# Causal attention, then two windowed-attention layers with gated MLPs, over eight sequences

A Trainium2 kernel in raw Bass, and a series of changes to it. Each change is traced through the code, then its result is given.

The kernel runs two streams of ticks: A is a causal attention block for one sequence, F is two windowed-attention layers with gated MLPs for a sequence whose A part is finished. `ALONE_A` runs sequence 0 through A, the loop `pe.Fori(0, SEQS - 1)` runs A of sequence `i + 1` beside F of sequence `i` in the order of `MERGED`, and `ALONE_F` finishes the last sequence. A uses PSUM banks 0 to 2 and F uses banks 3 to 7. The engines are ordered only by semaphores, whose targets `after(s, rnd, n)` grow with the round. In A, each head's score maxima go to `negm`, are split into bf16 parts and are packed with the queries; in F, each score bank first receives the `band` mask and the score matmuls then accumulate onto it.

## The inputs

The reference program's inputs, by name, type and shape:

~~~text
L0_attn_x: float32 [8, 512, 128]
L0_attn_Wqkv: float32 [384, 128]
L0_attn_Wo: float32 [128, 128]
L0_attn_log_xi: float32 [16]
L0_attn_pi_gate_logit: float32 [16]
L0_attn_e_gate_logit: float32 [16]
L0_ffn_wqkv: float32 [2, 128, 1536]
L0_ffn_q_scale: float32 [2, 64]
L0_ffn_k_scale: float32 [2, 64]
L0_ffn_wo: float32 [2, 512, 128]
L0_ffn_ln_g: float32 [2, 128]
L0_ffn_ln_b: float32 [2, 128]
L0_ffn_w1: float32 [2, 128, 682]
L0_ffn_b1: float32 [2, 682]
L0_ffn_w2: float32 [2, 341, 128]
L0_ffn_b2: float32 [2, 128]
~~~

## The kernel

This version passes the check below. Parts that the changes do not touch are left out, as marked.

~~~python
from contextlib import ExitStack
import concourse.bass as bass
from concourse import mybir
F32 = mybir.dt.float32
BF16 = mybir.dt.bfloat16
I32 = mybir.dt.int32
ALU = mybir.AluOpType
ACT = mybir.ActivationFunctionType
AX = mybir.AxisListType
P = 128
SEQS, TOK, DM = 8, 512, 128
NT = TOK // P
AH, AD = 16, 8
PAIRS = AH // 2
LAYERS, FH, FD = 2, 8, 64
CH = FH // 2
WIN = 64
HID = int(DM * 4 * 2 / 3)
HCH = [(j * P, min(P, HID - j * P)) for j in range((HID + P - 1) // P)]
LNS = 2 + LAYERS
Q_PARTS, K_PARTS = (0, 0, 1, 1, 0, 2), (0, 1, 0, 1, 2, 0)
DECAY_ROW = len(Q_PARTS) * AD
MAX_ROW = DECAY_ROW + 6
K_SCORE, K_SHIFTED = MAX_ROW, MAX_ROW + 3
RSQRT_MAGIC = 0x5F3759DF
NEWTON = 3
RSQRT_STEPS = 2 + 3 * NEWTON
SECTION = {0: (0, 512), 1: (512, 384), 3: (896, 128), 2: (1024, 256)}
PT_COLS = 1280
PASS = [((0,), 0, 512), ((1, 3), 512, 512), ((2,), 1024, 256)]
GROUP = 4
GROUPS = AH // GROUP
ST_UNITS = len(PASS) * GROUP
A_SPREAD = 7
A_PROJ = 9
A_S = A_PROJ + 13
S_SLOTS = [slot for h in (0, 1, 4, 5, 8, 9, 12, 13)
           for slot in (((h, 3, 0),), ((h, 2, 0), (h, 0, 384)), ((h + 2, 3, 0),),
                        ((h + 2, 2, 0), (h + 2, 0, 384)), ((h, 1, 0), (h + 2, 1, 256)))]
SLOTS_PAIR = len(S_SLOTS) // PAIRS
S_MAXIMA = [7 * (n // SLOTS_PAIR) + (1, 3, 4, 6, 7)[n % SLOTS_PAIR] for n in range(len(S_SLOTS))]
A_MAXT = A_S + len(S_SLOTS) + 1
A_ST = A_MAXT + 5
A_TAIL = A_ST + GROUPS * ST_UNITS
A_TICKS = A_TAIL + 17
F_RSQRT, F_QKT, F_ATT = 11, 13, 18
F_WO = F_ATT + 13
F_LN = F_WO + 2
F_MLP = F_LN + 7
F_LAYER = F_MLP + 7
F_TICKS = LAYERS * F_LAYER + 3
A_PACE = ((0, 0.98), (A_PROJ, 0.98), (A_PROJ + 7, 2.77), (A_S + 1, 0.8), (A_MAXT, 1.0), (A_ST + 1, 1.18),
          (A_TAIL + 1, 0.98), (A_TAIL + 8, 0.98))
F_PACE = (((0, 1.22), (1, 1.82), (13, 1.22), (F_ATT, 2.55), (F_WO, 1.95), (F_WO + 1, 1.22), (F_MLP, 1.95), (F_MLP + 2, 1.22)),
          ((0, 1.22), (1, 1.82), (13, 1.22), (F_ATT, 2.55), (F_WO, 1.95), (F_WO + 1, 1.22), (F_MLP, 1.95), (F_MLP + 2, 1.22)))
A_UNTIL = 0.94
def merged():
    def times(paces, ticks, until):
        share = [w for k in range(ticks) for w in [[w for first, w in paces if first <= k][-1]]]
        return [until * sum(share[:k]) / sum(share) for k in range(ticks)]
    layers = [(F_LAYER * l + first, w) for l in range(LAYERS) for first, w in F_PACE[l]]
    at = [(t, "A", k) for k, t in enumerate(times(A_PACE, A_TICKS, A_UNTIL))]
    at += [(t, "F", k) for k, t in enumerate(times(layers, F_TICKS, 1.0))]
    return [(who, k) for _, who, k in sorted(at)]
def build(nc, x, consts, a_w, a_vec, f_w, f_vec, out):
    (ident_d, causal_d, band_d, posfreq_d, pos_d, sign_d, rope_d) = consts
    (awqk_d, awv_d, awo_d) = a_w
    (pi_gate_d, log_xi_d, e_gate_d) = a_vec
    (wqkv_d, wo_d, w1_d, w2_d) = f_w
    (qkscale_d, ln_gb_d, b1_d, b2_d) = f_vec
    with ExitStack() as ctx:
        def sb(name, shape, dt=F32):
            return ctx.enter_context(nc.sbuf_tensor(name, shape, dt))
        ident = sb("ident", [P, P])
        ident_b = sb("ident_b", [P, P], BF16)
        causal = sb("causal", [P, 2, P], BF16)
        band = sb("band", [P, 2, P], BF16)
        mean_w = sb("mean_w", [P, P])
        awqk = sb("awqk", [P, 4, P])
        awv = sb("awv", [P, P])
        awo = sb("awo", [P, P])
        wqkv = sb("wqkv", [P, LAYERS, 3 * CH * P])
        wo = sb("wo", [P, LAYERS, CH, P])
        w1 = sb("w1", [P, LAYERS, 2 * HID])
        w2 = sb("w2", [P, LAYERS, len(HCH), P])
        ln_gb = sb("ln_gb", [P, LAYERS, 2])
        b1 = sb("b1", [P, LAYERS, 2, len(HCH)])
        b2 = sb("b2", [P, LAYERS])
        a_rot = sb("a_rot", [P, 4, TOK])
        f_rot = sb("f_rot", [P, LAYERS, 4, NT, FD])
        qkscale = sb("qkscale", [P, LAYERS, 2, FD])
        gate = sb("gate", [P, 4])
        sign = sb("sign", [P, 1])
        dec = sb("dec", [AH, 8])
        x_in = sb("x_in", [P, NT, DM])
        xT = sb("xT", [P, TOK])
# ... lines 97 to 103 left out
        kP = sb("kP", [P, PAIRS, TOK], BF16)
        negm = sb("negm", [P, NT, 2, PAIRS])
        negm_r = sb("negm_r", [P, NT, 2, PAIRS])
        negm_p = sb("negm_p", [P, NT, 2, 3, PAIRS], BF16)
        mT = sb("mT", [2 * 3 * PAIRS, TOK], BF16)
        vA = sb("vA", [P, NT, AH, 32])
        pT = sb("pT", [P, GROUP, PT_COLS])
        oP = sb("oP", [P, TOK])
        rl = sb("rl", [P, 2, NT, GROUP])
        oN = sb("oN", [P, NT, AH, AD])
        oA = sb("oA", [P, TOK])
        x1T = sb("x1T", [P, TOK])
# ... lines 116 to 128 left out
        oT = r[:, 0:CH, :]
        gel = r[:, 0:len(HCH), :]
        hid = r[:, len(HCH):2 * len(HCH), :]
        rope = r[:, 0:2, :].rearrange("p a (b t d) -> p (a b) t d", t=NT, d=FD)
        causal_f = r[:, 2, 0:2 * P].rearrange("p (a k) -> p a k", a=2)
        band_f = r[:, 3, 0:2 * P].rearrange("p (a k) -> p a k", a=2)
        qT = sb("qT", [P, CH, TOK])
        kT = sb("kT", [P, CH, WIN + TOK])
        v_own = sb("v_own", [P, NT, FH, FD + 1])
        v_cross = sb("v_cross", [P, NT, FH, FD + 1])
# ... lines 139 to 143 left out
        ps = ctx.enter_context(nc.psum_tensor("ps", [P, 8, 512], F32))
        F_BANKS = 5
        def fbank(n):
            return ps[:, 3 + n % F_BANKS, :]
        per_round = {}
        def sem(name, per):
            s = ctx.enter_context(nc.semaphore(name))
            per_round[id(s)] = per
            return s
        def after(s, rnd, n):
            return rnd * per_round[id(s)] + n
        const_in = sem("const_in", 0)
        const_ready = sem("const_ready", 0)
# ... lines 157 to 265 left out
        def ring_bank(what):
            return ps[:, ring_at[what] % 2, :]
        MERGED = merged()
        ALONE_A = [("A", k) for k in range(A_TICKS)]
        ALONE_F = [("F", k) for k in range(F_TICKS)]
        N_CONST = 16 * (16 + 6 * LAYERS)
# ... lines 272 to 299 left out
            def pack(i):
                for side, (dst, order) in enumerate(((qP, Q_PARTS), (kP, K_PARTS))):
                    sp.wait_ge(a_lo, after(a_lo, i, side + 1))
                    sp.wait_ge(a_mid, after(a_mid, i, side + 1))
                    sp.wait_ge(a_hi, after(a_hi, i, side + 1))
                    for par in range(2):
                        for seg, p3 in enumerate(order):
                            row = 64 * par + AD * seg
                            sp.dma_start(dst[row:row + AD, :, :],
                                         part[64 * par:64 * par + 64, side, p3, :]).then_inc(a_packed, 16)
            def pack_max(i):
                sp.wait_ge(a_maxT_sb, after(a_maxT_sb, i, 1))
                for par in range(2):
                    row = 64 * par + MAX_ROW
                    sp.dma_start(qP[row:row + 3, :, :], mT[3 * PAIRS * par:3 * PAIRS * (par + 1), :]).then_inc(a_max_in, 16)
# ... lines 315 to 322 left out
        def _(pool):
# ... lines 324 to 328 left out
            pool.memset(vA[:, :, :, AD:AD + 1], 1.0).then_inc(const_ready, 1)
            def layers(k, i):
                l, k = divmod(k, F_LAYER)
                lay = i * LAYERS + l
# ... lines 333 to 352 left out
        def _(act):
# ... lines 354 to 363 left out
            def attention(k, i):
# ... lines 365 to 373 left out
                if k == A_PROJ + 3:
                    act.wait_ge(a_proj, after(a_proj, i, 5))
                    act.copy(vA[:, :, :, 0:AD], ps[:, 2, :].rearrange("p (t h d) -> p t h d", t=NT, h=AH)).then_inc(a_v, 1)
                if k == A_PROJ + 4:
                    act.wait_ge(a_rest, after(a_rest, i, 1))
# ... lines 379 to 405 left out
                if k == A_TAIL + 12:
                    act.wait_ge(a_ln_cent, after(a_ln_cent, i, 2))
                    act.activation(sq[:], xf[:], ACT.Square).then_inc(a_ln_sq, 1)
            def layers(k, i):
                l, k = divmod(k, F_LAYER)
                lay = i * LAYERS + l
# ... lines 412 to 474 left out
        def _(dve):
            pd = pre_dve
            cnt = [0]
            def link(ins):
                cnt[0] += 1
                ins.then_inc(pd, 1)
                dve.wait_ge(pd, cnt[0])
# ... lines 482 to 484 left out
            link(dve.tensor_copy(causal[:], causal_f))
            link(dve.tensor_copy(band[:], band_f))
            for l in range(LAYERS):
                for k in range(2):
                    sc = qkscale[:, l, k, :].unsqueeze(1).broadcast_to([P, NT, FD])
# ... lines 490 to 499 left out
            TWO_PI = 6.283185307179586
# ... lines 501 to 520 left out
            link(dve.tensor_tensor(dec[:, 6:7], dec[:, 5:6], dec[:, 2:3], ALU.mult))
            cpos, rest = prod[0:AH, 2, :], prod[0:AH, 3, :]
            for side, sgn in ((0, -1.0), (1, 1.0)):
                link(dve.tensor_scalar(cpos, prod[0:AH, 1, :], dec[:, 6:7], sgn, ALU.mult, ALU.mult))
                link(dve.tensor_copy(part[0:AH, side, 0, :], cpos))
                link(dve.tensor_tensor(rest, cpos, part[0:AH, side, 0, :], ALU.subtract))
                link(dve.tensor_copy(part[0:AH, side, 1, :], rest))
                link(dve.tensor_tensor(part[0:AH, side, 2, :], rest, part[0:AH, side, 1, :], ALU.subtract))
            dve.wait_ge(pre_act, 4)
            link(dve.tensor_copy(a_rot[:, 2, :], a_rot[:, 0, :]))
# ... lines 531 to 536 left out
            def a_products(i, units):
                for u in units:
                    dve.wait_ge(a_proj, after(a_proj, i, u + 1))
                    dve.tensor_tensor(prod[:, u, :], ps[:, (u + 1) % 3, :], a_rot[:, u, :], ALU.mult).then_inc(a_prod, 1)
            def a_rotated(i, side):
                dve.wait_ge(a_prod, after(a_prod, i, 2 * side + 2))
                dve.tensor_tensor(rot[:, side, :], prod[:, 2 * side, :], prod[:, 2 * side + 1, :], ALU.add).then_inc(a_rot_sum, 1)
            def a_remainder(i, side):
                dve.wait_ge(a_hi, after(a_hi, i, side + 1))
                dve.tensor_tensor(rot[:, side, :], rot[:, side, :], part[:, side, 0, :], ALU.subtract).then_inc(a_rest, 1)
            def a_lowest(i, side):
                dve.wait_ge(a_mid, after(a_mid, i, side + 1))
                dve.tensor_tensor(part[:, side, 2, :], rot[:, side, :], part[:, side, 1, :], ALU.subtract).then_inc(a_lo, 1)
            def attention(k, i, first):
                for n, (t0, src, dst) in enumerate(((0, xT, xn), (A_TAIL + 8, x1T, xf))):
                    if k == t0 + 3:
                        dve.wait_ge(a_ln_mean, after(a_ln_mean, i, n + 1))
                        if n and not first:
                            dve.wait_ge(f_mid, after(f_mid, (i - 1) * LAYERS, 1))
                        dve.tensor_tensor(dst[:], src[:], ps[:, 1, :], ALU.subtract).then_inc(a_ln_cent, 1)
                    if k == t0 + 6:
                        dve.wait_ge(a_ln_var, after(a_ln_var, i, n + 1))
                        dve.tensor_scalar(rstd[:, 0, :], ps[:, 1, 0:NT], 1e-5, None, ALU.add).then_inc(a_ln_rsqrt, 1)
                        rsqrt(dve, rstd[:, 1, :], rstd[:, 0, :], rstd[:, 2, :], a_ln_rsqrt, i, n * RSQRT_STEPS)
                    if k == t0 + 8:
                        dve.wait_ge(a_ln_spread, after(a_ln_spread, i, n + 1))
                        dve.wait_ge(a_ln_sq, after(a_ln_sq, i, n + 1))
                        dve.tensor_tensor(dst[:], dst[:], ps[:, 0, :], ALU.mult).then_inc(a_ln_out, 1)
                if k == A_PROJ + 1:
                    a_products(i, (0, 1))
                    a_rotated(i, 0)
                    a_products(i, (2,))
                if k == A_PROJ + 3:
                    a_remainder(i, 0)
                    a_products(i, (3,))
                    a_rotated(i, 1)
                if k == A_PROJ + 5:
                    a_lowest(i, 0)
                    a_remainder(i, 1)
                if k == A_PROJ + 7:
                    a_lowest(i, 1)
                if A_S <= k < A_S + len(S_SLOTS):
                    n = k - A_S
                    bank = ps[:, n % 3, :]
                    h = S_SLOTS[n][0][0]
                    dve.wait_ge(a_s, after(a_s, i, n + 1))
                    if n % SLOTS_PAIR == SLOTS_PAIR - 1:
                        dve.tensor_reduce(negm[:, 1, h % 2, h // 2:h // 2 + 2], bank.rearrange("p (a k) -> p a k", a=2), AX.X,
                                          ALU.max, negate=True).then_inc(a_max, 1)
                    else:
                        for h, t, off in S_SLOTS[n]:
                            dve.tensor_reduce(negm[:, t, h % 2, h // 2:h // 2 + 1], bank[:, off:off + P * (t + 1)], AX.X,
                                              ALU.max, negate=True).then_inc(a_max, 1)
                if k == A_MAXT - 1:
                    dve.wait_ge(a_max, after(a_max, i, S_MAXIMA[-1]))
                    dve.tensor_copy(negm_p[:, :, :, 0, :], negm[:]).then_inc(a_maxparts, 1)
                    dve.wait_ge(a_maxparts, after(a_maxparts, i, 1))
                    dve.tensor_tensor(negm_r[:], negm[:], negm_p[:, :, :, 0, :], ALU.subtract).then_inc(a_maxparts, 1)
                    dve.wait_ge(a_maxparts, after(a_maxparts, i, 2))
                    dve.tensor_copy(negm_p[:, :, :, 1, :], negm_r[:]).then_inc(a_maxparts, 1)
                    dve.wait_ge(a_maxparts, after(a_maxparts, i, 3))
                    dve.tensor_tensor(negm_p[:, :, :, 2, :], negm_r[:], negm_p[:, :, :, 1, :], ALU.subtract).then_inc(a_maxparts, 1)
                g, n = divmod(k - A_ST, ST_UNITS)
                if n == 5 and 1 <= g <= GROUPS:
                    g -= 1
                    dve.wait_ge(a_oT, after(a_oT, i, g + 1))
                    acc = ring_bank(("oT", g)).rearrange("p (t h d) -> p t h d", t=NT, h=GROUP)
                    dve.reciprocal(rl[:, g % 2], acc[:, :, :, AD]).then_inc(a_rl, 1)
                    dve.wait_ge(a_rl, after(a_rl, i, g + 1))
                    dve.tensor_tensor(oN[:, :, GROUP * g:GROUP * (g + 1), :], acc[:, :, :, 0:AD],
                                      rl[:, g % 2].unsqueeze(3).broadcast_to([P, NT, GROUP, AD]), ALU.mult).then_inc(a_norm, 1)
                if k == A_TAIL + 9:
                    dve.wait_ge(a_y, after(a_y, i, 1))
                    if not first:
                        dve.wait_ge(res_kept, after(res_kept, i - 1, 1))
                    dve.tensor_tensor(x1T[:], xT[:], ps[:, 0, :], ALU.add).then_inc(a_x1, 1)
            def shift(src):
                dve.tensor_copy(hT[0:64, :], src[0:64, :]).then_inc(f_shift, 1)
                dve.tensor_copy(hT[64:P, 1:TOK], src[64:P, 0:TOK - 1]).then_inc(f_shift, 1)
            def layers(k, i):
                l, k = divmod(k, F_LAYER)
                lay = i * LAYERS + l
                if l == LAYERS:
                    if k == 0:
                        dve.wait_ge(f_next, after(f_next, lay - 1, 1))
                        dve.wait_ge(res_kept, after(res_kept, i, 1))
                        dve.tensor_tensor(mid[:], cur[:], res[:], ALU.add).then_inc(y_sum, 1)
                    return
                src = xf if l == 0 else cur
                if k == 0:
# ... lines 627 to 635 left out
                if 3 <= k < 3 + 2 * NT:
# ... lines 637 to 639 left out
                    dve.tensor_reduce(ss[:, 0, u, :], sqf[:, u % 2, :].rearrange("p (h d) -> p h d", h=FH),
                                      AX.X, ALU.add).then_inc(f_ss, 1)
                    if u >= 2:
                        dve.wait_ge(f_rope, after(f_rope, lay, u - 1))
# ... lines 644 to 657 left out
                if F_RSQRT < k <= F_RSQRT + NT:
# ... lines 659 to 662 left out
                    dve.tensor_tensor(rv, rv, ss[:, 1, u, :].unsqueeze(2).broadcast_to([P, FH, FD]),
                                      ALU.mult).then_inc(f_unit_v, 1)
                v = k - F_ATT
                if 3 <= v < 3 + 2 * NT:
                    w = v - 3
# ... lines 668 to 678 left out
                if 0 <= v < 2 * NT:
                    dve.wait_ge(f_s, after(f_s, lay, v + 1))
                    sc = fbank(v % 2).rearrange("p (c k) -> p c k", c=CH)
                    dve.tensor_reduce(nm[:, v % 2], sc, AX.X, ALU.max, negate=True).then_inc(f_max, 1)
                    dve.wait_ge(f_max, after(f_max, lay, v + 1))
                    if v >= 2:
# ... lines 685 to 704 left out
                for j, (_, w) in enumerate(HCH):
                    if k == F_MLP + (3, 3, 4)[j]:
                        dve.wait_ge(f_w1, after(f_w1, lay, len(HCH) + j + 1))
                        dve.wait_ge(f_gelu, after(f_gelu, lay, j + 1))
                        dve.scalar_tensor_tensor(hid[0:w, j, :], fbank(3 + len(HCH) + j)[0:w], b1[0:w, l, 0, j:j + 1],
# ... lines 710 to 724 left out
        def _(pe):
            def transpose4(bank, src):
                for t in range(4):
                    last = pe.transpose(bank[:, P * t:P * t + P], src(t), ident[:])
                return last
            def variance(bank, squares):
                for t in range(NT):
                    last = pe.matmul(bank[:, t:t + 1], squares[:, P * t:P * t + P], mean_w[:, 0:1], start=True, stop=True)
                return last
            def spread(bank, y):
                for t in range(NT):
                    last = pe.matmul(bank[:, P * t:P * t + P], y[:, 1, t:t + 1].broadcast_to([P, P]), ident[:],
                                     start=True, stop=True)
                return last
# ... lines 739 to 741 left out
            def a_ring_free(i, what):
                n = ring_at[what]
                if n >= 2:
                    kind, m = ring[n - 2]
                    if kind == "st":
                        pe.wait_ge(a_exp, after(a_exp, i, m + 1))
                    else:
                        pe.wait_ge(a_norm, after(a_norm, i, m + 1))
            def a_values(i, g, j):
                col, w = SECTION[j]
                unit = [n for n, (tiles, _, _) in enumerate(PASS) if j in tiles][0]
                pe.wait_ge(a_exp, after(a_exp, i, ST_UNITS * g + GROUP * (unit + 1)))
                if j == 0 and g:
                    pe.wait_ge(a_o_sb, after(a_o_sb, i, g))
                for hh in range(GROUP):
                    last = pe.matmul(ps[32 * hh:32 * hh + 32, 2, P * j:TOK], vA[:, j, GROUP * g + hh, :],
                                     pT[:, hh, col:col + w], start=(j == 0), stop=(j == 2))
                if j == 2:
                    last.then_inc(a_pv, 1)
            def attention(k, i, first):
                if k == 0:
                    pe.wait_ge(x_loaded, after(x_loaded, i, 16))
# ... lines 764 to 766 left out
                for n, (t0, src) in enumerate(((0, xT), (A_TAIL + 8, x1T))):
                    if k == t0 + 2:
                        if n:
                            pe.wait_ge(a_x1, after(a_x1, i, 1))
                        else:
                            pe.wait_ge(xT_sb, after(xT_sb, i, 1))
                        pe.matmul(ps[:, 1, :], mean_w[:], src[:], start=True, stop=True).then_inc(a_ln_mean, 1)
                    if k == t0 + 5:
                        pe.wait_ge(a_ln_sq, after(a_ln_sq, i, n + 1))
# ... lines 776 to 779 left out
                if k == A_PROJ:
                    pe.wait_ge(a_ln_out, after(a_ln_out, i, 1))
                    for u in range(3):
                        pe.matmul(ps[:, (u + 1) % 3, :], awqk[:, u, :], xn[:], start=True, stop=True).then_inc(a_proj, 1)
                if k == A_PROJ + 2:
                    pe.wait_ge(a_prod, after(a_prod, i, 2))
                    pe.matmul(ps[:, 1, :], awqk[:, 3, :], xn[:], start=True, stop=True).then_inc(a_proj, 1)
                    for t in range(NT):
                        last = pe.matmul(ps[:, 2, P * t:P * t + P], xn[:, P * t:P * t + P], awv[:], start=True, stop=True)
                    last.then_inc(a_proj, 1)
                if A_S <= k < A_S + len(S_SLOTS):
                    n = k - A_S
                    if n == 0:
                        pe.wait_ge(a_packed, after(a_packed, i, 16 * 4 * len(Q_PARTS)))
                        pe.wait_ge(a_v, after(a_v, i, 1))
                    if n >= 3:
# ... lines 796 to 812 left out
                if 0 <= m < GROUPS * ST_UNITS:
# ... lines 814 to 818 left out
                    off = 0
                    for c, j in enumerate(PASS[n // GROUP][0]):
                        w = SECTION[j][1]
                        bank = ring_bank(("st", m))
                        pe.matmul(bank[:, off:off + w], kP[rows, h // 2, P * j:P * j + P], qP[rows, h // 2, P * j:TOK],
                                  start=(c == 0), stop=False, skip_group_check=True)
                        last = pe.matmul(bank[:, off:off + P], ident_b[:], causal[:, 1, :], start=False, stop=True,
                                         skip_group_check=True)
                        off += w
                    last.then_inc(a_st, 1)
                if n == 1 and 1 <= g <= GROUPS:
                    a_values(i, g - 1, 2)
                if n == 4 and 1 <= g <= GROUPS:
                    pe.wait_ge(a_o_sb, after(a_o_sb, i, g))
                    a_ring_free(i, ("oT", g - 1))
                    transpose4(ring_bank(("oT", g - 1)), lambda t: oP[:, P * t:P * t + P]).then_inc(a_oT, 1)
                if n in (5, 9, 10) and 0 <= g < GROUPS:
                    a_values(i, g, {5: 0, 9: 1, 10: 3}[n])
                if k == A_TAIL + 6:
                    pe.wait_ge(a_norm, after(a_norm, i, GROUPS))
                    transpose4(ps[:, 2, :], lambda t: oN[:, t].rearrange("p h d -> p (h d)")).then_inc(a_oN_T, 1)
                if k == A_TAIL + 8:
                    pe.wait_ge(a_oA, after(a_oA, i, 1))
                    pe.matmul(ps[:, 0, :], awo[:], oA[:], start=True, stop=True).then_inc(a_y, 1)
            def layers(k, i):
                l, k = divmod(k, F_LAYER)
                lay = i * LAYERS + l
                if l == LAYERS:
                    if k == 1:
                        pe.wait_ge(y_sum, after(y_sum, i, 2))
                        transpose4(fbank(0), lambda t: mid[:, P * t:P * t + P]).then_inc(y_ps, 1)
                    return
                if 1 <= k < 1 + 3 * NT:
                    u = k - 1
# ... lines 853 to 859 left out
                    pe.matmul(fbank(u), hT[:, P * t:P * t + P], wqkv[:, l, CH * P * kind:CH * P * (kind + 1)],
                              start=True, stop=True).then_inc(f_proj, 1)
                if F_QKT <= k < F_QKT + NT:
                    for u in (2 * (k - F_QKT), 2 * (k - F_QKT) + 1):
# ... lines 864 to 873 left out
                        transpose4(fbank(3 * NT + u), lambda c: r[:, u, P * c:P * c + P]).then_inc(f_qkT, 1)
                v = k - F_ATT
                if 2 <= v < 2 + 2 * NT:
                    w = v - 2
# ... lines 878 to 881 left out
                if 3 <= v < 3 + 2 * NT:
# ... lines 883 to 889 left out
                    for c in range(CH):
                        h = 2 * c + par
                        cols = slice((FD + 1) * c, (FD + 1) * (c + 1))
                        pe.matmul(fbank(3)[0:64, cols], pTf[:, w % 2, c, 0:64], v_cross[:, t, h, :],
                                  start=True, stop=True, skip_group_check=True)
                        last = pe.matmul(fbank(3)[64:P, cols], pTf[:, w % 2, c, 64:P], v_own[:, t, h, :],
                                         start=True, stop=True, skip_group_check=True)
                    last.then_inc(f_o, 1)
                if 5 <= v < 5 + 2 * NT and v % 2:
                    t = (v - 5) // 2
                    pe.wait_ge(f_norm, after(f_norm, lay, 2 * t + 2))
                    if t:
                        pe.wait_ge(f_oT_sb, after(f_oT_sb, lay, t))
                    transpose4(fbank(4), lambda c: oS[:, t % 2, 2 * c:2 * c + 2, :].rearrange("p h d -> p (h d)")).then_inc(f_oT, 1)
                if 0 <= v < 2 * NT:
                    t, par = divmod(v, 2)
                    if v == 0:
                        pe.wait_ge(f_qkT_sb, after(f_qkT_sb, lay, 2 * NT))
                    if v >= 2:
                        pe.wait_ge(f_shifted, after(f_shifted, lay, v - 1))
                    bank = fbank(v % 2)
                    rows = slice(64 * par, 64 * par + 64)
                    pe.matmul(bank.rearrange("p (c k) -> p c k", c=CH), ident_b[:],
                              band[:, 0 if t else 1, :].unsqueeze(1).broadcast_to([P, CH, P]),
                              start=True, stop=False, skip_group_check=True)
                    for c in range(CH):
                        q0 = P * t
                        even, odd = bank[0:64, P * c:P * c + P], bank[64:P, P * c:P * c + P]
                        pe.matmul(even, qT[rows, c, q0:q0 + 64], kT[rows, c, q0:q0 + 128],
                                  start=False, stop=True, skip_group_check=True)
                        last = pe.matmul(odd, qT[rows, c, q0 + 64:q0 + 128], kT[rows, c, q0 + 64:q0 + 192],
                                         start=False, stop=True, skip_group_check=True)
                    last.then_inc(f_s, 1)
                if k == F_WO:
                    pe.wait_ge(f_oT_sb, after(f_oT_sb, lay, NT))
                    for c in range(CH):
                        last = pe.matmul(fbank(0), wo[:, l, c, :], oT[:, c, :], start=(c == 0), stop=(c == CH - 1))
                    last.then_inc(f_wo, 1)
                if k == F_LN:
                    pe.wait_ge(f_shift, after(f_shift, lay, 4))
                    pe.matmul(fbank(1), mean_w[:], hT[:], start=True, stop=True).then_inc(f_ln_mean, 1)
                if k == F_LN + 3:
                    pe.wait_ge(f_ln_sq, after(f_ln_sq, lay, 1))
                    variance(fbank(1), sqf[:, 0, :]).then_inc(f_ln_var, 1)
                if k == F_LN + 5:
                    pe.wait_ge(f_ln_rsqrt, after(f_ln_rsqrt, lay, RSQRT_STEPS))
                    spread(fbank(2), rstd_f).then_inc(f_ln_spread, 1)
                for n, j, when in ((0, 0, 0), (0, 1, 0), (0, 2, 0), (1, 0, 1), (1, 1, 1), (1, 2, 3)):
                    if k == F_MLP + when:
                        j0, w = HCH[j]
                        j0 += HID * (1 - n)
                        if (n, j) == (0, 0):
                            pe.wait_ge(f_ln_gb, after(f_ln_gb, lay, 1))
                        if (n, j) == (1, 2):
                            pe.wait_ge(f_gelu, after(f_gelu, lay, 1))
                        pe.matmul(fbank(3 + len(HCH) * n + j)[0:w], w1[:, l, j0:j0 + w], nT[:],
                                  start=True, stop=True).then_inc(f_w1, 1)
                if k == F_MLP + 5:
                    pe.wait_ge(f_hid, after(f_hid, lay, len(HCH)))
                    for j, (_, w) in enumerate(HCH):
                        last = pe.matmul(fbank(4), w2[0:w, l, j, :], hid[0:w, j, :], start=(j == 0), stop=(j == len(HCH) - 1))
                    last.then_inc(f_w2, 1)
            for who, k in ALONE_A:
                attention(k, 0, True)
            with pe.Fori(0, SEQS - 1) as i:
                for who, k in MERGED:
                    if who == "A":
                        attention(k, i + 1, False)
                    else:
                        layers(k, i)
            for who, k in ALONE_F:
                layers(k, SEQS - 1)
def kernel(L0_attn_x, L0_attn_Wqkv, L0_attn_Wo, L0_attn_log_xi, L0_attn_pi_gate_logit,
           L0_attn_e_gate_logit, L0_ffn_wqkv, L0_ffn_q_scale, L0_ffn_k_scale, L0_ffn_wo,
           L0_ffn_ln_g, L0_ffn_ln_b, L0_ffn_w1, L0_ffn_b1, L0_ffn_w2, L0_ffn_b2):
    import math
    import numpy as np
    import concourse.bacc as bacc
    from concourse.bass_utils import run_bass_kernel_spmd
    f32 = np.float32
    rows = np.arange(P)
    par, dim, pair = rows // 64, (rows % 64) // PAIRS, rows % PAIRS
    head = 2 * pair + par
    order = np.array([2 * p + a for a in range(2) for p in range(PAIRS)])
    neg = f32(-1e30)
    q_, k_ = np.arange(P)[:, None], np.arange(P)[None, :]
    causal = np.stack([np.where(k_ <= q_, f32(0), neg), np.where(k_ >= q_, f32(0), neg)], 1).astype(f32)
    a, b = np.arange(WIN)[:, None], np.arange(WIN)[None, :]
    own, before = np.where(b <= a, f32(0), neg), np.where(b >= a, f32(0), neg)
    none = np.full((WIN, WIN), neg)
    band = np.stack([np.block([[before, own], [before, own]]), np.block([[none, own], [before, own]])], 1).astype(f32)
    kfrac = np.arange(0, AD, 2, dtype=f32) / f32(AD)
    inv = (f32(math.pi) ** (f32(1.0) - kfrac)).astype(f32)
    pos = np.arange(TOK, dtype=f32)
    posfreq = (pos[None, :] * inv[dim // 2][:, None]).astype(f32)
    sign = np.where(dim % 2 == 0, f32(-1), f32(1)).astype(f32)[:, None]
    half = np.arange(0, FD, 2, dtype=f32)
    inv_freq = (f32(1.0) / (f32(10000.0) ** (half / f32(FD)))).astype(f32)
    freqs = (pos[:, None] * inv_freq[None, :]).astype(f32)
    freqs = np.concatenate([freqs, freqs], -1).astype(np.float64)
    base = (half + f32(0.4 * FD)) / f32(1.4 * FD)
    power = (pos - f32(TOK // 2)) / f32(WIN // 2)
    scale = (base[None, :] ** power[:, None]).astype(f32)
    scale = np.concatenate([scale, scale], -1).astype(np.float64)
    rsign = np.where(np.arange(FD) < FD // 2, -1.0, 1.0)
    cos, sin = np.cos(freqs), np.sin(freqs) * rsign
    rope = np.stack([8.0 * cos * scale, 8.0 * sin * scale, cos / scale, sin / scale]).astype(f32)
    rope = rope.reshape(4, NT, P, FD).transpose(2, 0, 1, 3)
    W = np.asarray(L0_attn_Wqkv)
    at = head * AD + dim
    swapped = head * AD + (dim ^ 1)
    awqk = np.stack([W[at].T, W[swapped].T, W[DM + at].T, W[DM + swapped].T], 1)
    b1 = np.zeros((LAYERS, P, 2, len(HCH)), f32)
    for j, (j0, w) in enumerate(HCH):
        for s in range(2):
            b1[:, :w, s, j] = np.asarray(L0_ffn_b1)[:, HID * s + j0:HID * s + j0 + w]
    qk = np.stack([np.asarray(L0_ffn_q_scale), np.asarray(L0_ffn_k_scale)], 1)
    arrays = {
        "x": np.asarray(L0_attn_x),
        "ident": np.eye(P, dtype=f32), "causal": causal, "band": band, "posfreq": posfreq,
        "pos": np.broadcast_to(pos, (AH, TOK)), "sign": sign, "rope": rope,
        "awqk": awqk, "awv": W[2 * DM:].T, "awo": np.asarray(L0_attn_Wo).T,
        "pi_gate": np.asarray(L0_attn_pi_gate_logit)[head][:, None],
# ... lines 1013 to 1015 left out
        "w2": np.asarray(L0_ffn_w2), "qkscale": np.broadcast_to(qk[None], (P,) + qk.shape),
        "ln_gb": np.stack([np.asarray(L0_ffn_ln_g).T, np.asarray(L0_ffn_ln_b).T], 2), "b1": b1,
        "b2": np.asarray(L0_ffn_b2).T,
    }
    arrays = {f"in_{k}": np.ascontiguousarray(v) for k, v in arrays.items()}
    nc = bacc.Bacc("TRN2", target_bir_lowering=False, num_devices=1)
    d = {k[3:]: nc.dram_tensor(k, v.shape, mybir.dt.from_np(v.dtype), kind="ExternalInput").ap()
         for k, v in arrays.items()}
    out = nc.dram_tensor("out", (SEQS, TOK, DM), F32, kind="ExternalOutput").ap()
    build(nc, d["x"],
          [d[k] for k in ("ident", "causal", "band", "posfreq", "pos", "sign", "rope")],
          [d[k] for k in ("awqk", "awv", "awo")], [d[k] for k in ("pi_gate", "log_xi", "e_gate")],
          [d[k] for k in ("wqkv", "wo", "w1", "w2")],
          [d[k] for k in ("qkscale", "ln_gb", "b1", "b2")], out)
    r = run_bass_kernel_spmd(nc, [arrays], core_ids=[0])
    return r.results[0]["out"]
~~~

## The check

Each version is built for the chip and then run in the instruction-level simulator with its race detector on. The run must end, and the outputs must be finite and agree with the reference within bounds. A version can fail by a data race (a PSUM bank conflict among them), a semaphore race, a deadlock, NaN or inf, wrong values, a read of memory that it has not written, or a refusal by the build. The simulator fills memory that was never written with NaN and refuses most reads of bytes that still belong to an earlier tile.

## Change 1, to the kernel above

~~~diff
--- before.py
+++ after.py
@@ -49,18 +49,33 @@
 F_MLP = F_LN + 7
 F_LAYER = F_MLP + 7
 F_TICKS = LAYERS * F_LAYER + 3
-A_PACE = ((0, 0.98), (A_PROJ, 0.98), (A_PROJ + 7, 2.77), (A_S + 1, 0.8), (A_MAXT, 1.0), (A_ST + 1, 1.18),
-          (A_TAIL + 1, 0.98), (A_TAIL + 8, 0.98))
-F_PACE = (((0, 1.22), (1, 1.82), (13, 1.22), (F_ATT, 2.55), (F_WO, 1.95), (F_WO + 1, 1.22), (F_MLP, 1.95), (F_MLP + 2, 1.22)),
-          ((0, 1.22), (1, 1.82), (13, 1.22), (F_ATT, 2.55), (F_WO, 1.95), (F_WO + 1, 1.22), (F_MLP, 1.95), (F_MLP + 2, 1.22)))
+W_A, W_PACK, W_S, W_MAXT, W_ST = 0.98, 2.77, 0.8, 1.0, 1.18
+W_F, W_PROJ, W_ATT, W_MLP = 1.22, 1.82, 2.55, 1.95
 A_UNTIL = 0.94
 def merged():
-    def times(paces, ticks, until):
-        share = [w for k in range(ticks) for w in [[w for first, w in paces if first <= k][-1]]]
-        return [until * sum(share[:k]) / sum(share) for k in range(ticks)]
-    layers = [(F_LAYER * l + first, w) for l in range(LAYERS) for first, w in F_PACE[l]]
-    at = [(t, "A", k) for k, t in enumerate(times(A_PACE, A_TICKS, A_UNTIL))]
-    at += [(t, "F", k) for k, t in enumerate(times(layers, F_TICKS, 1.0))]
+    a = [W_A] * A_TICKS
+    for k in range(A_PROJ + 7, A_S + 1):
+        a[k] = W_PACK
+    for k in range(len(S_SLOTS)):
+        a[A_S + 1 + k] = W_S
+    for k in range(A_MAXT, A_ST + 1):
+        a[k] = W_MAXT
+    for k in range(GROUPS * ST_UNITS):
+        a[A_ST + 1 + k] = W_ST
+    f = [W_F] * F_TICKS
+    for l in range(LAYERS):
+        for k in range(1, 13):
+            f[F_LAYER * l + k] = W_PROJ
+        for k in range(13):
+            f[F_LAYER * l + F_ATT + k] = W_ATT
+        for k in (F_WO, F_MLP, F_MLP + 1, F_MLP + 5):
+            f[F_LAYER * l + k] = W_MLP
+    at = []
+    for who, cost, until in (("A", a, A_UNTIL), ("F", f, 1.0)):
+        done, total = 0.0, sum(cost)
+        for k, c in enumerate(cost):
+            at.append((until * done / total, who, k))
+            done += c
     return [(who, k) for _, who, k in sorted(at)]
 def build(nc, x, consts, a_w, a_vec, f_w, f_vec, out):
     (ident_d, causal_d, band_d, posfreq_d, pos_d, sign_d, rope_d) = consts
~~~

The change replaces the `A_PACE` and `F_PACE` tables with named weights that fill per-tick cost lists inside `merged()`, and gives tick `F_MLP + 5` the weight `W_MLP`. Two things are to be checked: whether `merged()` lists every A and F tick once and in rising order, and whether the signals behind the `f_mid` and `res_kept` waits come earlier in the resulting interleaving.

The list `a` has `A_TICKS` = 133 positive entries and `f` has `F_TICKS` = 97. Each entry appends one tuple with time `until * done / total`, and `done` grows after every append. The highest F index given a weight is `F_LAYER + F_MLP + 5` = 92, inside the list. Sorted, the 230 tuples hold every tick once, with A and F each in rising order.

The A weights cover the ticks of the old table: 2.77 on 16 to 22, 0.8 on 23 to 62, 1.0 on 63 to 68, 1.18 on 69 to 116, total 145.39. Tick `F_MLP + 5` lifts a layer from 84.02 to 84.75 and F from 171.70 to 173.16.

The `f_mid` wait is in A tick 127, at time 0.902. F ticks up to 84 start before it under both weightings, and it asks for an increment of layer 0, whose ticks all start before 0.490. The `res_kept` wait is in A tick `A_TAIL + 9` = 125, at 0.889. F ticks up to 83 start before it, against 82 with the tables. No F tick has moved from in front of either wait to behind it.

Verdict: it passes the check.

Result: the version passed the check.

## Change 2, to the kernel above

~~~diff
--- before.py
+++ after.py
@@ -915,7 +915,9 @@
                     for c in range(CH):
                         q0 = P * t
                         even, odd = bank[0:64, P * c:P * c + P], bank[64:P, P * c:P * c + P]
-                        pe.matmul(even, qT[rows, c, q0:q0 + 64], kT[rows, c, q0:q0 + 128],
+                        pe.matmul(even[:, 0:64], qT[rows, c, q0:q0 + 64], kT[rows, c, q0 + 64:q0 + 128],
+                                  start=False, stop=True, skip_group_check=True)
+                        pe.matmul(even[:, 64:128], qT[rows, c, q0:q0 + 64], kT[rows, c, q0:q0 + 64],
                                   start=False, stop=True, skip_group_check=True)
                         last = pe.matmul(odd, qT[rows, c, q0 + 64:q0 + 128], kT[rows, c, q0 + 64:q0 + 192],
                                          start=False, stop=True, skip_group_check=True)
~~~

The change splits the `even` score matmul in two, writing the keys `q0 + 64:q0 + 128` of `kT` to columns 0:64 and the keys `q0:q0 + 64` to columns 64:128. Two things are to be checked: whether the `band` mask already in `bank` has its blocks in that column order, and whether the rows of `v_cross` match the resulting key order in `pTf`.

The mask is put in `bank` first, by the `ident_b` matmul with `start=True`, and its upper half is `[before, own]`, or `[none, own]` at `t == 0`. Key j sits in column 64 + j of `kT`, so `kT[rows, c, q0 + 64:q0 + 128]` holds the queries' own window and `q0:q0 + 64` the window before. After the split, `before` (or `none`) lies on own-window scores, and `own` lies on scores of the earlier window. The mask blocks are in the opposite order.

`pTf[:, w % 2, c, 0:64]` is contracted with `v_cross[:, t, h, :]` row by row. Rows 0:64 of `v_cross` are the earlier window and rows 64:128 the own window, the order in which the unsplit matmul wrote its columns.

Take query 128, with `t` = 1 and a = 0. `before` admits all of b = 0 to 63, so scores of keys 128 to 191, mostly future ones, become the weights of values 64 to 127. `own` admits only b = 0, so the score of key 64 weighs value 128. The weights multiply values that their keys do not belong to, and the even windows come out wrong.

Verdict: it gives wrong values.

Result: the version gave wrong values.

~~~text
output 0 (8, 512, 128): relative error 6.536e-01 (under 2e-2 is asked for); farthest at (5, 141, 8): -50.165565490722656 for 39.50012969970703
~~~

## Change 3, on top of change 1

~~~diff
--- before.py
+++ after.py
@@ -34,9 +34,9 @@
 A_SPREAD = 7
 A_PROJ = 9
 A_S = A_PROJ + 13
-S_SLOTS = [slot for h in (0, 1, 4, 5, 8, 9, 12, 13)
-           for slot in (((h, 3, 0),), ((h, 2, 0), (h, 0, 384)), ((h + 2, 3, 0),),
-                        ((h + 2, 2, 0), (h + 2, 0, 384)), ((h, 1, 0), (h + 2, 1, 256)))]
+S_SLOTS = [slot for h in range(0, AH, 2)
+           for slot in (((h, 3, 0),), ((h, 2, 0), (h, 0, 384)), ((h + 1, 3, 0),),
+                        ((h + 1, 2, 0), (h + 1, 0, 384)), ((h, 1, 0), (h + 1, 1, 256)))]
 SLOTS_PAIR = len(S_SLOTS) // PAIRS
 S_MAXIMA = [7 * (n // SLOTS_PAIR) + (1, 3, 4, 6, 7)[n % SLOTS_PAIR] for n in range(len(S_SLOTS))]
 A_MAXT = A_S + len(S_SLOTS) + 1
@@ -49,9 +49,9 @@
 F_MLP = F_LN + 7
 F_LAYER = F_MLP + 7
 F_TICKS = LAYERS * F_LAYER + 3
-W_A, W_PACK, W_S, W_MAXT, W_ST = 0.98, 2.77, 0.8, 1.0, 1.18
-W_F, W_PROJ, W_ATT, W_MLP = 1.22, 1.82, 2.55, 1.95
-A_UNTIL = 0.94
+W_A, W_PACK, W_S, W_MAXT, W_ST = 0.9, 2.5, 0.8, 1.0, 0.8
+W_F, W_PROJ, W_ATT, W_MLP = 1.0, 1.5, 3.5, 2.0
+A_UNTIL = 0.97
 def merged():
     a = [W_A] * A_TICKS
     for k in range(A_PROJ + 7, A_S + 1):
@@ -593,14 +593,14 @@
                 if A_S <= k < A_S + len(S_SLOTS):
                     n = k - A_S
                     bank = ps[:, n % 3, :]
-                    h = S_SLOTS[n][0][0]
+                    pair = n // SLOTS_PAIR
                     dve.wait_ge(a_s, after(a_s, i, n + 1))
                     if n % SLOTS_PAIR == SLOTS_PAIR - 1:
-                        dve.tensor_reduce(negm[:, 1, h % 2, h // 2:h // 2 + 2], bank.rearrange("p (a k) -> p a k", a=2), AX.X,
+                        dve.tensor_reduce(negm[:, 1, :, pair], bank.rearrange("p (a k) -> p a k", a=2), AX.X,
                                           ALU.max, negate=True).then_inc(a_max, 1)
                     else:
                         for h, t, off in S_SLOTS[n]:
-                            dve.tensor_reduce(negm[:, t, h % 2, h // 2:h // 2 + 1], bank[:, off:off + P * (t + 1)], AX.X,
+                            dve.tensor_reduce(negm[:, t, h % 2, pair:pair + 1], bank[:, off:off + P * (t + 1)], AX.X,
                                               ALU.max, negate=True).then_inc(a_max, 1)
                 if k == A_MAXT - 1:
                     dve.wait_ge(a_max, after(a_max, i, S_MAXIMA[-1]))
~~~

The change pairs heads `h` and `h + 1` in `S_SLOTS`, indexes `negm` by `pair`, and sets new pacing weights. Two things are to be checked: whether the fifth slot's two heads, which lie in different row halves of `qP` and `kP`, can share one `ps` bank without colliding writes, and whether each maximum lands in the `negm` entry of its own head.

Packing writes parity `par` at `row = 64 * par + AD * seg`, so even heads occupy rows from 0 and odd heads rows from 64 of `qP` and `kP`. In the version it starts from, the fifth slot holds `h` and `h + 2`, of one parity. Now `S_SLOTS[4]` is `((0, 1, 0), (1, 1, 256))`. Both heads write `ps[:, 4 % 3, :]`, which is bank 1, at columns 0:256 and 256:512 over all 128 query partitions. Their operands start at partitions 0 and 64, so they are two row tiles.

The Trainium skill's PSUM page says that different row tiles may not access one bank at the same time, disjoint columns included, and that software must order them. `a_s` rises once per slot, as `after(a_s, i, n + 1)` shows, so the first matmul gives the second nothing to wait for. Two 256-column writes into the same quadrants of bank 1 are unordered.

The maxima themselves are placed well. Group `pair` holds heads 2·`pair` and 2·`pair` + 1, and `negm[:, 1, :, pair]` receives the two halves in parity order. The collision at slot 4 stands regardless.

Verdict: it fails with a data race.

Result: the version failed with a data race.

~~~text
PsumBankConflict: PSUM bank conflict (core 0): PE WRITE(ps) and the earlier PE WRITE(ps) both use PSUM bank 1, partitions 0-31, and nothing orders them: the earlier instruction is PE instruction #34 and engine PE is only synchronized with PE instructions through #27. PSUM collision: two Tensor Engine matmuls from different row tiles (stationary operands at SBUF partitions 0 and 64, tiling mode 64x128) write the same PSUM bank quadrant (partitions 0-127 and 0-127) without ordering. The PE array runs different row tiles of one tiling mode concurrently; on trn2 this is NRT error 1004 (PSUM_COLLISION) at 4 or more fp32 columns per matmul and silently wrong sums at 1-2 columns. Order the two with a semaphore wait, or put them on different banks. (neuron-cc's scheduler fences such pairs, in a pass concourse does not run; Tile serializes the accesses to each PSUM bank.)
[cut]
~~~

## Change 4, on top of change 1

~~~diff
--- before.py
+++ after.py
@@ -49,9 +49,9 @@
 F_MLP = F_LN + 7
 F_LAYER = F_MLP + 7
 F_TICKS = LAYERS * F_LAYER + 3
-W_A, W_PACK, W_S, W_MAXT, W_ST = 0.98, 2.77, 0.8, 1.0, 1.18
-W_F, W_PROJ, W_ATT, W_MLP = 1.22, 1.82, 2.55, 1.95
-A_UNTIL = 0.94
+W_A, W_PACK, W_S, W_MAXT, W_ST = 0.9, 2.5, 0.8, 1.0, 0.8
+W_F, W_PROJ, W_ATT, W_MLP = 1.0, 1.5, 3.5, 2.0
+A_UNTIL = 0.97
 def merged():
     a = [W_A] * A_TICKS
     for k in range(A_PROJ + 7, A_S + 1):
@@ -593,14 +593,14 @@
                 if A_S <= k < A_S + len(S_SLOTS):
                     n = k - A_S
                     bank = ps[:, n % 3, :]
-                    h = S_SLOTS[n][0][0]
+                    pair = n // SLOTS_PAIR
                     dve.wait_ge(a_s, after(a_s, i, n + 1))
                     if n % SLOTS_PAIR == SLOTS_PAIR - 1:
-                        dve.tensor_reduce(negm[:, 1, h % 2, h // 2:h // 2 + 2], bank.rearrange("p (a k) -> p a k", a=2), AX.X,
+                        dve.tensor_reduce(negm[:, 1, :, pair], bank.rearrange("p (a k) -> p a k", a=2), AX.X,
                                           ALU.max, negate=True).then_inc(a_max, 1)
                     else:
                         for h, t, off in S_SLOTS[n]:
-                            dve.tensor_reduce(negm[:, t, h % 2, h // 2:h // 2 + 1], bank[:, off:off + P * (t + 1)], AX.X,
+                            dve.tensor_reduce(negm[:, t, h % 2, pair:pair + 1], bank[:, off:off + P * (t + 1)], AX.X,
                                               ALU.max, negate=True).then_inc(a_max, 1)
                 if k == A_MAXT - 1:
                     dve.wait_ge(a_max, after(a_max, i, S_MAXIMA[-1]))
~~~

The change indexes the `negm` writes by `pair = n // SLOTS_PAIR`, with the fifth slot of each pair writing both parities, and sets new pacing weights while `S_SLOTS` stays as it was. Two things are to be checked: whether the heads in each `S_SLOTS` group map one to one onto the `negm` entries written, and whether the new `merged()` order keeps the `f_mid` and `res_kept` waits satisfiable.

`S_SLOTS` still groups heads `h` and `h + 2`, so group 0 is heads 0 and 2, both of parity 0. Slot 0 is `((0, 3, 0),)` and writes `negm[:, 3, 0, 0:1]`. Slot 2 is `((2, 3, 0),)` and, with `pair` = 0, writes the same entry. DVE waits only on `a_s` between the two writes. PE's scores for slot 2 come under no `a_max` wait, since that starts at `if n >= 3:`, so `a_s` reaching 3 says nothing about slot 0's write. The Trainium skill's VectorE page says that the drain between DVE operations is no data-visibility fence. The two writes of one entry are unordered, and one head's maximum is lost whichever lands last.

A second fault follows later. For `t` of 0, 2 and 3, each group leaves the other parity of its `pair` unwritten, and `dve.tensor_copy(negm_p[:, :, :, 0, :], negm[:])` reads it at tick 62. The double write is at tick 24, so it is met first.

The pacing holds: F ticks up to 84 precede the `res_kept` wait and up to 86 the `f_mid` wait, against 83 and 84 in the version it starts from.

Verdict: it fails with a data race.

Result: the version failed with a data race.

~~~text
RaceCondition: Single-core race (core 0)
WRITE(negm) without proper synchronization with prior op WRITE(negm) which is DVE instruction #73, but this WRITE is only synchronized with DVE instructions through #72.
Prior Instruction I-1613 : DVE TensorReduce wait:S[a_s]>=1 out=[dt.float32@negm_set+48:[[64, 128], [1, 1]]] in=[dt.float32@ps_set:[[4096, 128], [1, 512]]] op=AluOpType.max axis=AxisListType.X negate=True  update:S[a_max]++1
Current Instruction I-1618 : DVE TensorReduce wait:S[a_s]>=3 out=[dt.float32@negm_set+48:[[64, 128], [1, 1]]] in=[dt.float32@ps_set+1024:[[4096, 128], [1, 512]]] op=AluOpType.max axis=AxisListType.X negate=True  update:S[a_max]++1
~~~
